# A change to a kernel

A Trainium2 kernel in raw Bass. Each change is traced through the code before it is run; then its result is given, and at the end why.

## The inputs

From the reference program:

~~~python
kernel_name = 'mk_gnn_resnorm_d2_gnn_r8_bd3a6d'
~~~

The reference program's inputs, by name, type and shape:

~~~text
x: float32 [12500, 32]
src: int32 [400000]
dst: int32 [400000]
edge_attr_2: float32 [400000, 2]
edge_attr_3: float32 [400000, 3]
edge_weight: float32 [400000]
L0_gnn_weight: float32 [9, 32, 32]
L0_gnn_root_w: float32 [32, 32]
L0_gnn_root_b: float32 [32]
L1_gnn_w1: float32 [1, 64]
L1_gnn_b1: float32 [64]
L1_gnn_w2: float32 [64, 384]
L1_gnn_b2: float32 [384]
~~~

## The kernel

This version passes the check below. Parts that the changes do not touch are left out, as marked.

~~~python
from contextlib import ExitStack
import concourse.bass as bass
from concourse import mybir
ALU = mybir.AluOpType
ACT = mybir.ActivationFunctionType
F32 = mybir.dt.float32
I32 = mybir.dt.int32
AX_X = mybir.AxisListType.X
P = 128
N = 12500
E = 400000
C = 32
T = E // P
G = 5
U = 5
B = T // (G * U)
TPP = 25
PL = T // TPP
WINDOW = 64
NP, NJ = 125, 100
TW = 6
HID = 64
R = 384
MUL = 8
ROW = 96
EPS = 1e-5
SLOTS = 3
CREDIT = U
SLOT = [u % SLOTS for u in range(U)]
AGO = [u - max(w for w in range(u - U, u) if SLOT[w % U] == SLOT[u]) for u in range(U)]
def back(g, u, k):
    return (g, u - k) if u >= k else (g - 1, u - k + U)
def place(g, u):
    return (g, u) if u < U else (g + 1, u - U)
def done(g, u):
    return g * U + (u + 1)
def freed(g, u):
    return g * U + (u - AGO[u] + 1 + CREDIT)
def filled(g, u, each):
    same = [w for w in range(U) if SLOT[w] == SLOT[u]]
    return g * (len(same) * each) + (same.index(u) + 1) * each
def build_program(nc, x, src, dst, edge_attr_2, edge_attr_3, edge_weight, weight0, root_w, root_b,
                  w1, b1, w2, b2, out):
    spans_dram = nc.dram_tensor("spans_dram", (PL, TW), F32).ap()
    table_dram = nc.dram_tensor("table_dram", (N, ROW), F32).ap()
    with ExitStack() as whole:
        def sbuf(name, shape, dtype=F32, scope=whole):
            return scope.enter_context(nc.sbuf_tensor(name, shape, dtype))
        keep = {
            "acc": sbuf("acc", [P, 12800]),
            "rel_t": sbuf("rel_t", [P, T]),
            "rho_t": sbuf("rho_t", [P, T, 3]),
            "nodes": sbuf("nodes", [P, NJ * C]),
            "ident": sbuf("ident", [P, P]),
            "iota": sbuf("iota", [P, WINDOW]),
            "window": sbuf("window", [P, WINDOW]),
            "level": sbuf("level", [48, C]),
            "share": sbuf("share", [48, 1]),
            "base_f": sbuf("base_f", [P, B * TW]),
            "base_now": sbuf("base_now", [1, B * TW]),
            "base_i": sbuf("base_i", [1, B * U], I32),
            "span_i": sbuf("span_i", [1, 1], I32),
            "idx": [sbuf("idx_a", [P, 3, G], I32), sbuf("idx_b", [P, 2, G], I32)],
        }
        spline_layer(nc, keep, x, src, dst, edge_attr_2, edge_attr_3, weight0, root_w, root_b, spans_dram, table_dram)
        tensor_edges(nc, keep, src, table_dram, edge_weight, w1, b1, w2, b2)
        tensor_nodes(nc, keep, out)
ROWSPLIT = ((0, 112), (112, NP))
EDGES = G * P
def unit_edges(array, i, u0, n):
    part = array[bass.ds(i * (U * EDGES) + u0 * EDGES, n * EDGES)]
    return part.rearrange("(u p j) -> p u j", u=n, j=G)
def unit_vectors(array, i, n):
    part = array[bass.ds(i * (U * EDGES), U * EDGES)]
    return part.rearrange("(u p j) c -> p u (j c)", u=U, j=G)
def load_passes(eng, keep):
    return eng.value_load(keep["span_i"][0:1, 0:1], min_val=0, max_val=N - 1) // WINDOW + 1
def start_passes(dve, keep, step, steps):
    dve.tensor_scalar(keep["window"][:, :], keep["iota"][:, :], -float(WINDOW), None, ALU.add)
    dve.tensor_scalar(keep["base_now"][:, :], keep["base_f"][0:1, :], -float(WINDOW), None, ALU.add).then_inc(step, 1)
    dve.wait_ge(step, steps + 1)
    return steps + 1
def next_pass(dve, keep, step, before):
    dve.tensor_scalar(keep["window"][:, :], keep["window"][:, :], float(WINDOW), None, ALU.add)
    dve.tensor_scalar(keep["base_now"][:, :], keep["base_now"][:, :], float(WINDOW), None, ALU.add).then_inc(step, 1)
    dve.wait_ge(step, before + 1)
    dve.tensor_scalar(keep["base_i"][:, :].rearrange("o (b u) -> o b u", u=U),
                      keep["base_now"][:, :].rearrange("o (b w) -> o b w", w=TW)[:, :, 0:U], float(N), None, ALU.min).then_inc(step, 1)
    dve.wait_ge(step, before + 2)
def load_offsets(nc, keep, first, n=U):
    row = keep["base_i"][0:1, bass.ds(first, n)]
    _, values = nc.values_load_multi_w_load_instructions(row, engines=(mybir.EngineType.DVE,), min_val=0, max_val=N,
                                                         skip_runtime_bounds_check_because="first destinations are node numbers, and clamped to N")
    return values
def load_indices(sp, src, idx, idx_landed, half, i):
    u0, n = ((0, 3), (3, 2))[half]
    sp.dma_start(idx[half][:, :, :], unit_edges(src, i, u0, n)).then_inc(idx_landed[half], 16)
def gather_unit(pool, table, idx, rows, width, u, gathers_begun, rows_landed):
    pool.sem_inc(gathers_begun, 1)
    for j in range(G):
        pool.indirect_dma_start(out=rows[u][:, j, 0:width], out_offset=None, in_=table,
                                in_offset=bass.IndirectOffsetOnAxis(ap=idx[u // 3][:, u % 3, j:j + 1], axis=0)
                                ).then_inc(rows_landed[u], 16)
PARTS = ((0, 10), (10, 20), (30, 20), (50, 20), (70, 20), (90, 10))
CHUNKS = len(PARTS)
Q = max(q for _, q in PARTS)
def part_of(nodes, n):
    q0, q = PARTS[n]
    return nodes[0:NP, q0 * C:(q0 + q) * C].rearrange("p (q c) -> p q c", c=C)
def variance(dve, square, var, link):
    link(dve.tensor_reduce(var, square, AX_X, ALU.add))
    return dve.tensor_scalar(var, var, 1.0 / C, EPS, ALU.mult, ALU.add)
def scale(dve, part, var, approx, half, link):
    link(dve.reciprocal(approx, approx))
    link(dve.tensor_tensor(half, approx, var, ALU.mult))
    link(dve.scalar_tensor_tensor(out=half, in0=half, scalar=-0.5, in1=approx, op0=ALU.mult, op1=ALU.mult))
    link(dve.scalar_tensor_tensor(out=var, in0=half, scalar=1.5, in1=approx, op0=ALU.add, op1=ALU.mult))
    return dve.tensor_tensor(part, part, var.unsqueeze(2).to_broadcast(list(part.shape)), ALU.mult)
def spline_layer(nc, keep, x, src, dst, edge_attr_2, edge_attr_3, weight0, root_w, root_b, spans_dram, table_dram):
    acc, rel_t, rho_t, nodes, ident, base_f, idx = (keep[k] for k in ("acc", "rel_t", "rho_t", "nodes", "ident", "base_f", "idx"))
    K = 9 * C
    CH = K // 3
    UG = U * G
    STEPS = 11
    HALF = 6400
    with ExitStack() as ctx:
        def sbuf(name, shape, dtype=F32):
            return ctx.enter_context(nc.sbuf_tensor(name, shape, dtype))
        def psum(name, shape):
            return ctx.enter_context(nc.psum_tensor(name, shape, F32))
        def ring(name, shape, dtype=F32, n=SLOTS):
            return [sbuf(f"{name}{k}", shape, dtype) for k in range(n)]
        def sem(name):
            return ctx.enter_context(nc.semaphore(name))
        rows = ring("rows", [P, G, C], n=U)
        spread = ring("spread", [P, G, K + 1])
        hot = ring("hot", [P, G, WINDOW])
        flat = ring("flat", [WINDOW, K + 1])
        sums = sbuf("sums", [CH + 1, 3, U * WINDOW])
        wk = sbuf("wk", [CH + 1, 3, C + 1])
        dst_s = sbuf("dst_s", [P, U, G], I32)
        pos_s = sbuf("pos_s", [P, U, G * 2])
        vec_s = sbuf("vec_s", [P, U, G * 3])
        factors = sbuf("factors", [P, UG, 6])
        square = sbuf("square", [P, UG, 3])
        length, near, fix = sbuf("length", [P, UG]), sbuf("near", [P, UG]), sbuf("fix", [P, UG])
        table = sbuf("table", [NP, NJ * ROW])
        dst_i = table[0:PL, 0:TPP * P].bitcast(I32)
        span5, spans, widest = sbuf("span5", [PL, U]), sbuf("spans", [PL, TW]), sbuf("widest", [1, 1])
        rw, rws = sbuf("rw", [P, P]), sbuf("rws", [P, P])
# ... lines 151 to 159 left out
        sums_ps = [sums_all[:, n, :] for n in range(SLOTS)]
        pair = psum("pair", [P, 2, 512])
        msg_ps, own_ps, side_ps = psum("msg_ps", [P, 512]), psum("own_ps", [P, 512]), psum("side_ps", [P, 512])
        x_ps, root_ps = [pair[:, n, :] for n in range(2)], [msg_ps, side_ps]
        fold_ps = [bank[:, 0:3 * WINDOW].rearrange("k (c w) -> k c w", c=3) for bank in (pair[:, 0, :], pair[:, 1, :], side_ps)]
        agg_ps = [pair, sums_all]
        window_ps = own_ps[:, 0:WINDOW]
        basis = [own_ps[:, WINDOW + n * 9 * G:WINDOW + (n + 1) * 9 * G].rearrange("e (t k) -> e t k", k=9) for n in range(SLOTS)]
        dst_landed, nodes_landed, rw_landed, bias_landed = sem("dst_landed"), sem("nodes_landed"), sem("rw_landed"), sem("bias_landed")
        ident_made, zeroed, spans_ready, spans_stored = sem("ident_made"), sem("zeroed"), sem("spans_ready"), sem("spans_stored")
        base_landed, span_ready, step, prep = sem("base_landed"), sem("span_ready"), sem("l0_step"), sem("prep")
        rw_turned, rw_ready, x_turned, x_copied = sem("rw_turned"), sem("rw_ready"), sem("x_turned"), sem("x_copied")
        root_ready, root_used = sem("root_ready"), sem("root_used")
        wk_landed, wk_ready = sem("wk_landed"), sem("wk_ready")
        idx_landed = [sem("l0_idx_a_landed"), sem("l0_idx_b_landed")]
        gathers_begun, window_ready, stream_landed, drained = sem("l0_gathers_begun"), sem("l0_window_ready"), sem("stream_landed"), sem("drained")
        rows_landed = [sem(f"l0_rows_landed{n}") for n in range(U)]
        basis_ready, spread_ready, hot_ready, near_ready = sem("basis_ready"), sem("spread_ready"), sem("l0_hot_ready"), sem("near_ready")
        summed, sums_ready, msg_ready, added = sem("summed"), sem("sums_ready"), sem("l0_msg_ready"), sem("l0_added")
        flat_ready, folded, folds_begun = sem("flat_ready"), sem("folded"), sem("folds_begun")
        agg_turned, agg_used, centred, squared = sem("agg_turned"), sem("agg_used"), sem("centred"), sem("squared")
        var_ready, root_taken, normal, table_ready = sem("var_ready"), sem("root_taken"), sem("normal"), sem("table_ready")
        table_stored, adds_done, normal_step = sem("table_stored"), sem("adds_done"), sem("normal_step")
        acc_zeroed = sem("acc_zeroed")
        block = ctx.enter_context(nc.Block())
        GROUPS = [(n, min(4, (NJ - n) // 4)) for n in range(0, NJ, 16)]
        @block.sync
        def _(sp):
            for h in range(2):
                load_indices(sp, src, idx, idx_landed, h, 0)
            by_batch = dst.rearrange("(p f) -> p f", p=PL)
            by_node = x.rearrange("(p j) c -> p (j c)", p=NP)
            for lo, hi in ROWSPLIT:
                sp.dma_start(dst_i[lo:hi, :], by_batch[lo:hi, :]).then_inc(dst_landed, 16)
            sp.wait_ge(zeroed, 1)
            for q in range(4):
                sp.dma_start(rws[q * C:(q + 1) * C, q * C:(q + 1) * C], root_w).then_inc(rw_landed, 16)
            sp.dma_start(bias[:, :, :], root_b.rearrange("(o p c) -> o p c", o=1, p=1).to_broadcast([1, 4, C])).then_inc(bias_landed, 16)
            for lo, hi in ROWSPLIT:
                sp.dma_start(nodes[lo:hi, :], by_node[lo:hi, :]).then_inc(nodes_landed, 16)
            for c in range(3):
                sp.dma_start(wk[0:CH, c, 0:C], weight0[3 * c:3 * c + 3].rearrange("k i o -> (k i) o")).then_inc(wk_landed, 16)
            def load_streams(i):
                sp.dma_start(dst_s[:, :, :], unit_edges(dst, i, 0, U)).then_inc(stream_landed, 16)
                sp.dma_start(pos_s[:, :, :], unit_vectors(edge_attr_2, i, 2)).then_inc(stream_landed, 16)
                sp.dma_start(vec_s[:, :, :], unit_vectors(edge_attr_3, i, 3)).then_inc(stream_landed, 16)
            load_streams(0)
            sp.wait_ge(spans_ready, 1)
            sp.dma_start(spans_dram, spans[:, :]).then_inc(spans_stored, 16)
            sp.wait_ge(spans_stored, 16)
            sp.dma_start(base_f[:, :], spans_dram.rearrange("(o b) w -> o (b w)", o=1).to_broadcast([P, B * TW])).then_inc(base_landed, 16)
            sp.wait_ge(span_ready, 1)
            passes = load_passes(sp, keep)
            with sp.Fori(0, passes) as p:
                def body(i, after):
                    g = p * B + i
                    for h, (u0, u1) in enumerate(((0, 3), (3, U))):
                        for u in range(u0, u1):
                            sp.wait_ge(rows_landed[u], g * (16 * G) + 16 * G)
                        load_indices(sp, src, idx, idx_landed, h, after)
                with sp.Fori(0, B - 1) as i:
                    body(i, i + 1)
                body(B - 1, 0)
            for h in range(2):
                sp.wait_ge(idx_landed[h], passes * (B * 16) + 16)
            sp.wait_ge(stream_landed, passes * (B * 48) + 48)
            for u in range(U):
                sp.wait_ge(rows_landed[u], passes * (B * 16 * G) + 16 * G)
            sp.sem_inc(drained, 1)
            by_node = table_dram.rearrange("(p j) w -> p (j w)", p=NP)
            for n, (q0, q) in enumerate(PARTS):
                cols = slice(q0 * ROW, (q0 + q) * ROW)
                sp.wait_ge(table_ready, n + 1)
                for lo, hi in ROWSPLIT:
                    sp.dma_start(by_node[lo:hi, cols], table[lo:hi, cols]).then_inc(table_stored, 16)
            sp.wait_ge(table_stored, 32 * CHUNKS)
        @block.gpsimd
        def _(pool):
            pool.memset(ident[:, :], 0.0).then_inc(ident_made, 1)
            pool.wait_ge(ident_made, 1)
            pool.affine_select(out=ident[:, :], in_=ident[:, :], compare_op=ALU.not_equal, fill=1.0, base=0,
                               pattern=[[-1, P]], channel_multiplier=1).then_inc(ident_made, 1)
            pool.iota(keep["iota"][:, :], [[1, WINDOW]], base=0, channel_multiplier=0,
                      allow_small_or_imprecise_dtypes=True).then_inc(ident_made, 1)
            for u in range(U):
                if u in (0, 3):
                    pool.wait_ge(idx_landed[u // 3], 16)
                gather_unit(pool, x, idx, rows, C, u, gathers_begun, rows_landed)
            pool.wait_ge(span_ready, 1)
            passes = load_passes(pool, keep)
            with pool.Fori(0, passes) as p:
                with pool.Fori(0, B) as i:
                    g = p * B + i
                    for u in range(U):
                        pool.wait_ge(spread_ready, done(g, u))
                        if u in (0, 3):
                            pool.wait_ge(idx_landed[u // 3], g * 16 + 32)
                        gather_unit(pool, x, idx, rows, C, u, gathers_begun, rows_landed)
        @block.vector
        def _(dve):
            steps = [0]
            def link(ins):
                steps[0] += 1
                ins.then_inc(step, 1)
                dve.wait_ge(step, steps[0])
            dve.memset(rws[:, :], 0.0)
            link(dve.memset(wk[:, :, :], 0.0))
            dve.memset(wk[CH:CH + 1, 2, C:C + 1], 1.0).then_inc(wk_ready, 1)
            dve.sem_inc(zeroed, 1)
            dve.memset(ones[:, :], 1.0).then_inc(rw_ready, 1)
            for n in range(SLOTS):
                dve.memset(spread[n][:, :, K:K + 1], 1.0)
            dve.memset(acc[0:C + 1, 0:HALF], 0.0).then_inc(acc_zeroed, 1)
            dve.wait_ge(rw_turned, 1)
            dve.wait_ge(ident_made, 3)
            blocks = rw[:, :].rearrange("p (q c) -> p q c", c=C)
            link(dve.tensor_tensor(rw[:, :], x_ps[0][:, 0:P], ident[:, :], ALU.add))
            link(dve.tensor_reduce(mid_r[:, :], blocks, AX_X, ALU.add))
            link(dve.tensor_scalar(mid_r[:, :], mid_r[:, :], 1.0 / C, None, ALU.mult))
            dve.tensor_tensor(blocks, blocks, mid_r[:, :].unsqueeze(2).to_broadcast([P, 4, C]), ALU.subtract).then_inc(rw_ready, 1)
            dve.wait_ge(bias_landed, 16)
            link(dve.tensor_reduce(mid_b[:, :], bias[:, 0, :], AX_X, ALU.add))
            link(dve.tensor_scalar(mid_b[:, :], mid_b[:, :], 1.0 / C, None, ALU.mult))
            dve.tensor_tensor(bias[:, :, :], bias[:, :, :], mid_b[:, :].unsqueeze(2).to_broadcast([1, 4, C]), ALU.subtract).then_inc(rw_ready, 1)
            dve.wait_ge(dst_landed, 32)
            by_unit = dst_i.rearrange("p (u e) -> p u e", e=EDGES)
            dve.tensor_reduce(spans[:, 0:U], by_unit, AX_X, ALU.min)
            link(dve.tensor_reduce(span5[:, :], by_unit, AX_X, ALU.max))
            link(dve.tensor_tensor(span5[:, :], span5[:, :], spans[:, 0:U], ALU.subtract))
            dve.tensor_reduce(spans[:, U:U + 1], span5[:, :], AX_X, ALU.max).then_inc(spans_ready, 1)
            dve.wait_ge(spans_ready, 1)
            dve.memset(table[:, :], 0.0)
            dve.wait_ge(wk_landed, 48)
            link(dve.tensor_reduce(mid_w[:, :], wk[0:CH, :, 0:C], AX_X, ALU.add))
            link(dve.tensor_scalar(mid_w[:, :], mid_w[:, :], 1.0 / C, None, ALU.mult))
            dve.tensor_tensor(wk[0:CH, :, 0:C], wk[0:CH, :, 0:C], mid_w[:, :].unsqueeze(2).to_broadcast([CH, 3, C]), ALU.subtract).then_inc(wk_ready, 1)
            dve.wait_ge(base_landed, 16)
# ... lines 297 to 300 left out
            dve.wait_ge(span_ready, 1)
            passes = load_passes(dve, keep)
            def prepare(g, i):
                def chain(ins, k):
                    ins.then_inc(prep, 1)
                    dve.wait_ge(prep, g * STEPS + k)
                tiles = bass.ds(i * UG, UG)
                rel = rel_t[:, tiles].rearrange("e (u j) -> e u j", j=G)
                pos = pos_s[:, :, :].rearrange("e u (j c) -> e (u j) c", c=2)
# ... lines 310 to 314 left out
                chain(dve.tensor_scalar(pos, pos, 0.0, 1.0, ALU.max, ALU.min), 1)
                dve.tensor_tensor(rel, rel, base_f[:, bass.ds(i * TW, U)].unsqueeze(2).to_broadcast([P, U, G]), ALU.subtract)
                dve.tensor_reduce(length[:, :], square[:, :, :], AX_X, ALU.add)
                chain(dve.tensor_scalar(pos, pos, 2.0, -1.0, ALU.mult, ALU.add), 2)
                dve.tensor_scalar(f[:, :, :, 0], pos, -1.0, 0.0, ALU.mult, ALU.max)
                chain(dve.tensor_scalar(f[:, :, :, 2], pos, 0.0, None, ALU.max), 3)
                chain(dve.tensor_tensor(f[:, :, :, 1], f[:, :, :, 0], f[:, :, :, 2], ALU.add), 4)
                chain(dve.tensor_scalar(f[:, :, :, 1], f[:, :, :, 1], -1.0, 1.0, ALU.mult, ALU.add), 5)
            def directions(g, i):
                def chain(ins, k):
                    ins.then_inc(prep, 1)
                    dve.wait_ge(prep, g * STEPS + k)
                vec = vec_s[:, :, :].rearrange("e u (j c) -> e (u j) c", c=3)
                rho = rho_t[:, bass.ds(i * UG, UG), :]
                dve.wait_ge(near_ready, g + 1)
                chain(dve.reciprocal(near[:, :], near[:, :]), 6)
                chain(dve.tensor_tensor(fix[:, :], near[:, :], near[:, :], ALU.mult), 7)
                chain(dve.tensor_tensor(fix[:, :], fix[:, :], length[:, :], ALU.mult), 8)
                chain(dve.tensor_scalar(fix[:, :], fix[:, :], -0.5, 1.5, ALU.mult, ALU.add), 9)
                chain(dve.tensor_tensor(fix[:, :], near[:, :], fix[:, :], ALU.mult), 10)
                dve.tensor_tensor(rho[:, :, 0:2], vec[:, :, 1:3], fix[:, :].unsqueeze(2).to_broadcast([P, UG, 2]), ALU.mult)
                dve.tensor_tensor(rho[:, :, 2], vec[:, :, 0], fix[:, :], ALU.mult).then_inc(prep, 1)
            def build(g, i, u):
                s = SLOT[u]
                f = factors[:, u * G:(u + 1) * G, :]
                dve.wait_ge(summed, freed(g, u))
                dve.tensor_tensor(basis[s].rearrange("e t (a b) -> e t a b", b=3),
                                  f[:, :, 0:3].unsqueeze(3).to_broadcast([P, G, 3, 3]),
                                  f[:, :, 3:6].unsqueeze(2).to_broadcast([P, G, 3, 3]), ALU.mult).then_inc(basis_ready, 1)
                dve.tensor_tensor(hot[s][:, :, :], window_ps.unsqueeze(1).to_broadcast([P, G, WINDOW]),
                                  rel_t[:, bass.ds(i * UG + u * G, G)].unsqueeze(2).to_broadcast([P, G, WINDOW]), ALU.is_equal
                                  ).then_inc(hot_ready, 1)
                dve.wait_ge(basis_ready, done(g, u))
                dve.wait_ge(rows_landed[u], g * (16 * G) + 16 * G)
                dve.tensor_tensor(spread[s][:, :, 0:K].rearrange("e t (k c) -> e t k c", c=C),
                                  basis[s].unsqueeze(3).to_broadcast([P, G, 9, C]),
                                  rows[u][:, :, :].unsqueeze(2).to_broadcast([P, G, 9, C]), ALU.mult).then_inc(spread_ready, 1)
            def add(g, u, offset):
                dve.wait_ge(msg_ready, g + 2)
                dve.wait_ge(added, g * U + (u + CREDIT))
                at = acc[0:C + 1, bass.ds(offset, WINDOW)]
                dve.tensor_tensor(at, at, msg_ps[0:C + 1, u * WINDOW:(u + 1) * WINDOW], ALU.add).then_inc(added, 1)
            dve.sem_inc(summed, CREDIT)
            dve.sem_inc(msg_ready, 1)
            dve.sem_inc(added, CREDIT)
            LAG = 2
            with dve.Fori(0, passes) as p:
                next_pass(dve, keep, step, p * 2 + steps[0])
                dve.tensor_copy(window_ps, keep["window"][:, :]).then_inc(window_ready, 1)
                dve.wait_ge(window_ready, p + 1)
                prepare(p * B, 0)
                for u in range(LAG):
                    build(p * B, 0, u)
                directions(p * B, 0)
                def body(i, first, last):
                    g = p * B + i
                    if not first:
                        offsets = load_offsets(nc, keep, (i - 1) * U)
                    for u in range(U):
                        if u + LAG < U:
                            build(g, i, u + LAG)
                        elif not last:
                            if u + LAG == U:
                                prepare(g + 1, i + 1)
                            build(g + 1, i + 1, u + LAG - U)
                            if u + LAG == U:
                                directions(g + 1, i + 1)
                        if not first:
                            for w in ((), (0,), (1,), (2,), (3, 4))[u]:
                                add(g - 1, w, offsets[w])
                body(0, True, False)
                dve.wait_ge(acc_zeroed, 2)
                with dve.Fori(1, B - 1) as i:
                    body(i, False, False)
                body(B - 1, False, True)
                ends = load_offsets(nc, keep, (B - 1) * U)
                for u in range(U):
                    add(p * B + (B - 1), u, ends[u])
            linked = [0]
            def link_n(ins):
                linked[0] += 1
                ins.then_inc(normal_step, 1)
                dve.wait_ge(normal_step, linked[0])
            for n in range(CHUNKS + 2):
                if n < CHUNKS:
# ... lines 400 to 402 left out
                    dve.wait_ge(agg_turned, n + 1)
                    link_n(dve.tensor_scalar(some, agg[:, :, :, C], 1.0, None, ALU.max))
                    link_n(dve.reciprocal(some, some))
                    dve.tensor_tensor(own.rearrange("p (h q) c -> p h q c", h=2), agg[:, :, :, 0:C],
# ... lines 407 to 420 left out
        def _(pe):
# ... lines 422 to 446 left out
            pe.wait_ge(wk_ready, 2)
            pe.sem_inc(folded, CREDIT)
            pe.wait_ge(span_ready, 1)
            passes = load_passes(pe, keep)
            def sum_edges(g, u):
                s = SLOT[u]
                pe.wait_ge(hot_ready, done(g, u))
                pe.wait_ge(spread_ready, done(g, u))
                pe.wait_ge(flat_ready, freed(g, u))
                for j in range(G):
                    last = pe.matmul(sums_ps[s][0:WINDOW, 0:K + 1], hot[s][:, j, :], spread[s][:, j, :], start=(j == 0), stop=(j == G - 1))
                last.then_inc(summed, 1)
            def fold(g, u):
                pe.wait_ge(flat_ready, done(g, u) + CREDIT)
                pe.wait_ge(sums_ready, freed(g, u))
                pe.sem_inc(folds_begun, 1)
                for c in range(3):
                    last = pe.transpose(fold_ps[SLOT[u]][0:CH + 1, c, :], flat[SLOT[u]][:, c * CH:c * CH + CH + 1], ident[0:WINDOW, 0:WINDOW])
                last.then_inc(folded, 1)
            def weigh(g):
                pe.wait_ge(sums_ready, done(g, U - 1) + CREDIT)
                pe.wait_ge(added, g * U + CREDIT)
                for c in range(3):
                    m = CH + (c == 2)
                    last = pe.matmul(msg_ps[0:C + 1, 0:U * WINDOW], wk[0:m, c, :], sums[0:m, c, :], start=(c == 0), stop=(c == 2))
                last.then_inc(msg_ready, 1)
            with pe.Fori(0, passes) as p:
                sum_edges(p * B, 0)
                def body(i, first, last):
                    g = p * B + i
                    for u in range(1, U):
                        sum_edges(g, u)
                        if u == 1 and not first:
                            weigh(g - 1)
                        fold(g, u - 1)
                    if not last:
                        sum_edges(g + 1, 0)
                    fold(g, U - 1)
                    if last:
                        weigh(g)
                body(0, True, False)
                with pe.Fori(1, B - 1) as i:
                    body(i, False, False)
                body(B - 1, False, True)
            pe.wait_ge(added, passes * (B * U) + CREDIT)
            pe.sem_inc(adds_done, 1)
            for n, (q0, qn) in enumerate(PARTS):
# ... lines 494 to 502 left out
        def _(act):
# ... lines 504 to 519 left out
            passes = load_passes(act, keep)
            def load_streams(g, after):
                act.wait_ge(prep, g * STEPS + STEPS)
                act.dma_start(dst_s[:, :, :], unit_edges(dst, after, 0, U)).then_inc(stream_landed, 16)
                act.dma_start(pos_s[:, :, :], unit_vectors(edge_attr_2, after, 2)).then_inc(stream_landed, 16)
                act.dma_start(vec_s[:, :, :], unit_vectors(edge_attr_3, after, 3)).then_inc(stream_landed, 16)
            def lengths(g):
                act.wait_ge(prep, g * STEPS + 2)
                act.activation(near[:, :], length[:, :], ACT.Sqrt).then_inc(near_ready, 1)
            with act.Fori(0, passes) as p:
                lengths(p * B)
                def flatten(g, u):
                    act.wait_ge(summed, done(g, u) + CREDIT)
                    act.wait_ge(folded, freed(g, u))
                    act.activation(flat[SLOT[u]][:, :], sums_ps[SLOT[u]][0:WINDOW, 0:K + 1], ACT.Copy).then_inc(flat_ready, 1)
                def collect(g, u):
                    act.wait_ge(folded, done(g, u) + CREDIT)
                    act.wait_ge(msg_ready, g + 1)
                    act.activation(sums[:, :, u * WINDOW:(u + 1) * WINDOW], fold_ps[SLOT[u]][0:CH + 1, :, :], ACT.Copy).then_inc(sums_ready, 1)
                flatten(p * B, 0)
                def body(i, last):
                    g = p * B + i
                    for u in range(1, U):
                        flatten(g, u)
                        collect(g, u - 1)
                        if u == 1:
                            load_streams(g, 0 if last else i + 1)
                        if u == 3 and not last:
                            lengths(g + 1)
                    if not last:
                        flatten(g + 1, 0)
                    collect(g, U - 1)
# ... lines 552 to 573 left out
def tensor_edges(nc, keep, src, table_dram, edge_weight, w1, b1, w2, b2):
    acc, rel_t, rho_t, ident, idx = keep["acc"], keep["rel_t"], keep["rho_t"], keep["ident"], keep["idx"]
    c00, c01, c10 = 0.25, 0.25, (3.0 / 32.0) ** 0.5
    k0, k1, k2 = (1.0 / 32.0) ** 0.5, 3.0 ** 0.5 / 8.0, 0.375
    RA = 16 * 16
    OUTS = 16 + 3 * MUL
    I17 = 17
    HALF = 16 * I17
    X, Y = 3, G - 3
    with ExitStack() as ctx:
        def sbuf(name, shape, dtype=F32):
            return ctx.enter_context(nc.sbuf_tensor(name, shape, dtype))
        def ring(name, shape, dtype=F32):
            return [sbuf(f"{name}{n}", shape, dtype) for n in range(SLOTS)]
        def psum(name, shape):
            return ctx.enter_context(nc.psum_tensor(name, shape, F32))
        def sem(name):
            return ctx.enter_context(nc.semaphore(name))
        rows = [sbuf(f"rows1_{n}", [P, G, ROW]) for n in range(U)]
        dist_ab = sbuf("dist_ab", [P, 3 * G * P])
        DIST = ((0, 3), (3, U))
# ... lines 595 to 608 left out
        TURN = 320
        gathers_begun = sem("l1_gathers_begun")
        step, w_landed, w_zero, w_ready = sem("l1_step"), sem("w_landed"), sem("w_zero"), sem("w_ready")
        rows_landed = [sem(f"l1_rows_landed{n}") for n in range(U)]
        idx_landed, indices_done = [sem("l1_idx_a_landed"), sem("l1_idx_b_landed")], sem("l1_indices_done")
# ... lines 614 to 624 left out
        def load_dist(eng, i, h):
            u0, u1 = DIST[h]
            part = edge_weight[bass.ds(i * (U * G * P) + u0 * G * P, (u1 - u0) * G * P)]
            eng.dma_start(dist_ab[HID * h:HID * (h + 1), 0:(u1 - u0) * G * P],
                          part.rearrange("(o e) -> o e", o=1).to_broadcast([HID, (u1 - u0) * G * P])
                          ).then_inc(dist_landed[h], 16)
        @block.sync
        def _(sp):
            for h in range(2):
                sp.sem_inc(idx_landed[h], 16)
            for h in range(2):
                load_dist(sp, 0, h)
            sp.dma_start(w2raw[0:HID, :], w2).then_inc(w_landed, 16)
            sp.dma_start(w2raw[HID:HID + 1, :], b2.rearrange("(o r) -> o r", o=1)).then_inc(w_landed, 16)
            for h in range(2):
                sp.dma_start(w1c[HID * h:HID * (h + 1), :], w1.rearrange("o h -> h o")).then_inc(w_landed, 16)
                sp.dma_start(b1c[HID * h:HID * (h + 1), :], b1.rearrange("(h o) -> h o", o=1)).then_inc(w_landed, 16)
            passes = load_passes(sp, keep)
            with sp.Fori(0, passes) as p:
                def body(i, after):
                    g = p * B + i
                    for h, (u0, u1) in enumerate(DIST):
                        for u in range(u0, u1):
                            sp.wait_ge(rows_landed[u], (g + 1) * (16 * G))
                        load_indices(sp, src, idx, idx_landed, h, after)
                with sp.Fori(0, B - 1) as i:
                    body(i, i + 1)
                body(B - 1, 0)
            for h in range(2):
                sp.wait_ge(idx_landed[h], passes * (B * 16) + 16)
            sp.sem_inc(indices_done, 1)
        @block.gpsimd
        def _(pool):
            pool.sem_inc(prods_ready[1], CREDIT)
            passes = load_passes(pool, keep)
            with pool.Fori(0, passes) as p:
                with pool.Fori(0, B) as i:
                    g = p * B + i
                    for u in range(U):
                        pool.wait_ge(prods_ready[1], g * U + (u - U + 1 + CREDIT))
                        if u in (0, 3):
                            pool.wait_ge(idx_landed[u // 3], (g + 1) * 16)
                        gather_unit(pool, table_dram, idx, rows, ROW, u, gathers_begun, rows_landed)
        @block.scalar
        def _(act):
            act.activation(acc[0:48, 6400:], ident[0:48, 64:65].to_broadcast([48, 6400]), ACT.Copy).then_inc(acc_clear, 1)
            act.wait_ge(w_landed, 96)
            act.sem_inc(hidden_ready, CREDIT)
            passes = load_passes(act, keep)
            with act.Fori(0, passes) as p:
                act.wait_ge(window_ready, p + 2)
                def body(i, after):
                    g = p * B + i
                    for u in range(U):
                        s = SLOT[u]
                        tiles = bass.ds(i * (U * G) + u * G, G)
                        act.wait_ge(full_ready, freed(g, u))
                        act.activation(rho5[s][:, :, 0:3], rho_t[:, tiles, :], ACT.Copy)
                        act.activation(rho5[s][:, :, 3:5], rho_t[:, tiles, 0:2], ACT.Copy).then_inc(rho_ready, 1)
                        h = 0 if u < DIST[0][1] else 1
                        act.wait_ge(dist_landed[h], (g + 1) * 16)
                        act.wait_ge(radial_ready[1], freed(g, u))
                        act.activation(hidden[s][0:HID, :].rearrange("h (j p) -> h j p", p=P), dist[u].rearrange("h (p j) -> h j p", j=G), ACT.Relu, bias=b1c[HID * h:HID * (h + 1), 0:1],
                                       scale=w1c[HID * h:HID * (h + 1), 0:1]
                                       ).then_inc(hidden_ready, 1)
                        act.wait_ge(summed, freed(g, u))
                        for j in range(G):
                            last = act.activation(hot[s][:, j, :], keep["window"][:, :], ACT.Abs,
                                                  bias=rel_t[:, bass.ds(i * (U * G) + (u * G + j), 1)], scale=-1.0)
                        last.then_inc(apart_ready, 1)
                        act.wait_ge(apart_ready, done(g, u))
                        act.activation(hot[s][:, :, :], hot[s][:, :, :], ACT.Relu, bias=one[:, 0:1], scale=-1.0).then_inc(hot_ready, 1)
                        if u + 1 in (DIST[0][1], DIST[1][1]):
                            act.wait_ge(hidden_ready, done(g, u) + CREDIT)
                            load_dist(act, after, h)
                with act.Fori(0, B - 1) as i:
                    body(i, i + 1)
                body(B - 1, 0)
            for h in range(2):
                act.wait_ge(dist_landed[h], passes * (B * 16) + 16)
            act.sem_inc(dists_done, 1)
        @block.tensor
        def _(pe):
            pe.wait_ge(w_ready, 1)
            pe.sem_inc(radial_ready[1], CREDIT)
            passes = load_passes(pe, keep)
            def radials(g, u):
                s = SLOT[u]
                pe.wait_ge(hidden_ready, done(g, u) + CREDIT)
                for h, (j0, tiles) in enumerate(((0, X), (X, Y))):
                    pe.wait_ge(prods_ready[h], g * U + (u + CREDIT))
                    for j in range(tiles):
                        last = pe.matmul(radial[h][:, j, 0:R], hidden[s][:, (j0 + j) * P:(j0 + j + 1) * P], w2p[:, :],
                                         start=True, stop=True)
                    last.then_inc(radial_ready[h], 1)
            def sum_edges(g, u):
                s = SLOT[u]
                pe.wait_ge(full_ready, done(g, u) + CREDIT)
                pe.wait_ge(hot_ready, done(g, u))
                pe.wait_ge(added, freed(g, u))
                for j in range(G):
                    for k in range(2):
                        last = pe.matmul(sums_ps[s][k * WINDOW:(k + 1) * WINDOW, 0:HALF], hot[s][:, j, :],
                                         prods[s][:, j, MUL + 16 * k:MUL + 16 * (k + 1), :].rearrange("e o i -> e (o i)"),
                                         start=(j == 0), stop=(j == G - 1))
                last.then_inc(summed, 1)
            def turn(g, u):
                s = SLOT[u]
                pe.wait_ge(red_ready, done(g, u))
                for k in range(2):
                    last = pe.matmul(sums_ps[s][k * 32:(k + 1) * 32, TURN:TURN + WINDOW], red[s][:, :], ident[:, k * WINDOW:(k + 1) * WINDOW],
                                     start=True, stop=True)
                last.then_inc(turned, 1)
            with pe.Fori(0, passes) as p:
                radials(p * B, 0)
                def body(i, first, last):
                    g = p * B + i
                    for u in range(U):
                        if u + 1 < U:
                            radials(g, u + 1)
                        elif not last:
                            radials(g + 1, 0)
                        sum_edges(g, u)
                        if u >= 1 or not first:
                            turn(*back(g, u, 1))
                    if last:
                        turn(g, U - 1)
                body(0, True, False)
                with pe.Fori(1, B - 1) as i:
                    body(i, False, False)
                body(B - 1, False, True)
        @block.vector
        def _(dve):
# ... lines 758 to 767 left out
            used = ident[0:48, 0:64].rearrange("k (h w) -> k h w", w=32)[:, :, 0:16]
            dve.tensor_reduce(keep["share"][:, :], used, mybir.AxisListType.XY, ALU.add).then_inc(level_step, 1)
            dve.wait_ge(level_step, 1)
            dve.tensor_scalar(keep["share"][:, :], keep["share"][:, :], -1.0 / C, None, ALU.mult).then_inc(level_step, 1)
            dve.wait_ge(level_step, 2)
            dve.tensor_scalar(keep["level"][:, :].rearrange("k (h w) -> k h w", w=16), used, keep["share"][:, 0:1], None, ALU.add)
            K = HID + 1
# ... lines 775 to 782 left out
            dve.tensor_scalar(pb[:, :, MUL:16], r11[:, :, :, 1], k1, None, ALU.mult)
            dve.tensor_scalar(pb[:, :, 0:MUL], r11[:, :, :, 2], -k2 / 3.0, None, ALU.mult).then_inc(w_zero, 1)
            dve.wait_ge(w_zero, SLOTS + 2)
            dve.scalar_tensor_tensor(out=pb[:, :, 0:MUL], in0=r11[:, :, :, 0], scalar=k0, in1=pb[:, :, 0:MUL], op0=ALU.mult,
# ... lines 787 to 793 left out
            VEC = [P, G, 3, MUL]
            def inputs_a(g, i, u):
                s = SLOT[u]
                tiles = bass.ds(i * (U * G) + u * G, G)
                comp = rows[u][:, :, :].rearrange("e t (k w) -> e t k w", w=16)
                dve.wait_ge(rho_ready, done(g, u))
                dve.wait_ge(rows_landed[u], (g + 1) * (16 * G))
                dve.tensor_tensor(dots[:, :, :, :], comp[:, :, 1:4, 0:MUL], rho5[s][:, :, 0:3].unsqueeze(3).to_broadcast(VEC), ALU.mult
                                  ).then_inc(dots_ready, 1)
                dve.tensor_tensor(turn_a[:, :, :, :], comp[:, :, 3:6, 0:MUL], rho5[s][:, :, 1:4].unsqueeze(3).to_broadcast(VEC), ALU.mult)
                dve.tensor_tensor(turn_b[:, :, :, :], comp[:, :, 2:5, 0:MUL], rho5[s][:, :, 2:5].unsqueeze(3).to_broadcast(VEC), ALU.mult
                                  ).then_inc(turns_ready, 1)
            def inputs_b(g, u):
                s = SLOT[u]
                comp = rows[u][:, :, :].rearrange("e t (k w) -> e t k w", w=16)
                dve.wait_ge(dots_ready, done(g, u))
                dve.tensor_reduce(comp[:, :, 0, MUL:16], dots[:, :, :, :].rearrange("e t o v -> e t v o"), AX_X, ALU.add)
                dve.wait_ge(turns_ready, done(g, u))
                dve.tensor_tensor(comp[:, :, 1:4, MUL:16], turn_a[:, :, :, :], turn_b[:, :, :, :], ALU.subtract).then_inc(inputs_ready, 1)
            def products(g, u, h, first_of=None):
                s = SLOT[u]
                j0, tiles = ((0, X), (X, Y))[h]
                if h == 0:
                    dve.wait_ge(inputs_ready, done(g, u))
                    dve.wait_ge(summed, freed(g, u))
                dve.wait_ge(radial_ready[h], done(g, u) + (CREDIT if h else 0))
                comp = rows[u][:, j0:j0 + tiles, :].rearrange("e t (k w) -> e t k w", w=16)
                ra = radial[h][:, :, 0:RA].rearrange("e t (o i) -> e t o i", i=16)
# ... lines 822 to 829 left out
            def reduce_along(g, u):
                for h in range(2):
                    dve.wait_ge(prods_ready[h], done(g, u) + CREDIT)
                dve.tensor_reduce(along[:, :, :], prods[SLOT[u]][:, :, 0:MUL, 0:16], AX_X, ALU.add).then_inc(along_ready, 1)
            def spread_along(g, u):
                s = SLOT[u]
                VEC3 = [P, G, MUL, 3]
                dve.wait_ge(along_ready, done(g, u))
                dve.tensor_tensor(prods[s][:, :, 16:OUTS, 16].rearrange("e t (u o) -> e t u o", o=3),
                                  along[:, :, :].unsqueeze(3).to_broadcast(VEC3),
                                  rho5[s][:, :, 0:3].unsqueeze(2).to_broadcast(VEC3), ALU.mult).then_inc(full_ready, 1)
            def reduce_sums(g, u):
                s = SLOT[u]
                dve.wait_ge(summed, done(g, u) + CREDIT)
                dve.tensor_reduce(red[s][:, 0:16], sums_ps[s][:, 0:HALF].rearrange("w (o i) -> w o i", i=I17), AX_X, ALU.add
                                  ).then_inc(red_ready, 1)
            def add(g, u, offset):
                dve.wait_ge(turned, done(g, u))
                dve.wait_ge(added, g * U + (u + CREDIT))
                at = acc[0:48, bass.ds(offset, WINDOW)]
                dve.tensor_tensor(at, at, sums_ps[SLOT[u]][0:48, TURN:TURN + WINDOW], ALU.add).then_inc(added, 1)
            with dve.Fori(0, passes) as p:
                next_pass(dve, keep, step, p * 2 + steps)
                dve.sem_inc(window_ready, 1)
                inputs_a(p * B, 0, 0)
                inputs_b(p * B, 0)
                def body(i, first, last):
                    g = p * B + i
                    for u in range(U):
                        if not last or u + 1 < U:
                            gn, un = place(g, u + 1)
                            i_n = place(i, u + 1)[0]
                            ahead = True
                        else:
                            ahead = False
                        offset = products(g, u, 0, i * U + (u - 2) if u >= 2 or not first else None)
                        if ahead:
                            inputs_a(gn, i_n, un)
                        products(g, u, 1)
                        if ahead:
                            inputs_b(gn, un)
                        reduce_along(g, u)
                        if u >= 1 or not first:
                            reduce_sums(*back(g, u, 1))
                        spread_along(g, u)
                        if u >= 2 or not first:
                            add(*back(g, u, 2), offset)
                    if last:
                        ends = load_offsets(nc, keep, B * U - 2, 2)
                        reduce_sums(g, U - 1)
                        add(g, U - 2, ends[0])
                        add(g, U - 1, ends[1])
# ... lines 882 to 886 left out
def tensor_nodes(nc, keep, out):
    acc, nodes, level = keep["acc"], keep["nodes"], keep["level"]
    with ExitStack() as ctx:
        def ring(name, shape):
            return [ctx.enter_context(nc.sbuf_tensor(f"{name}{k}", shape, F32)) for k in range(2)]
        def sem(name):
            return ctx.enter_context(nc.semaphore(name))
        agg_ps = [ctx.enter_context(nc.psum_tensor(f"agg1_ps{n}", [P, 2, 512], F32)) for n in range(2)]
# ... lines 895 to 899 left out
        def _(pe):
            for n, (q0, qn) in enumerate(PARTS):
                if n >= 2:
                    pe.wait_ge(centred, n - 1)
                for q in range(qn):
                    h, at = q // (qn // 2), (q % (qn // 2)) * C
                    j = q0 + q
                    last = pe.matmul(agg_ps[n % 2][0:NP, h, at:at + C], acc[0:48, j:j + NJ * (NP - 1) + 1:NJ], level[:, :],
                                     start=True, stop=True)
                last.then_inc(turned, 1)
        @block.vector
        def _(dve):
            steps = [0]
            def link(ins):
                steps[0] += 1
                ins.then_inc(step, 1)
                dve.wait_ge(step, steps[0])
            for n in range(CHUNKS + 2):
                if n < CHUNKS:
                    q = PARTS[n][1]
                    agg = agg_ps[n % 2][0:NP, :, 0:(q // 2) * C].rearrange("p h (q c) -> p h q c", c=C)
                    part = part_of(nodes, n).rearrange("p (h q) c -> p h q c", h=2)
                    dve.wait_ge(turned, n + 1)
                    dve.tensor_tensor(part, part, agg, ALU.add).then_inc(centred, 1)
                if 1 <= n <= CHUNKS:
                    b, q = (n - 1) % 2, PARTS[n - 1][1]
                    if n >= 3:
                        dve.wait_ge(result, n - 2)
                    dve.wait_ge(squared, n)
                    variance(dve, sq[b][:, 0:q, :], var[b][:, 0:q], link).then_inc(var_ready, 1)
                if n >= 2:
                    b, q = n % 2, PARTS[n - 2][1]
                    dve.wait_ge(root_taken, n - 1)
                    scale(dve, part_of(nodes, n - 2), var[b][:, 0:q], rootv[b][:, 0:q], mean[b][:, 0:q], link).then_inc(result, 1)
        @block.scalar
        def _(act):
            for n in range(CHUNKS + 1):
                if n < CHUNKS:
                    act.wait_ge(centred, n + 1)
                    act.activation(sq[n % 2][:, 0:PARTS[n][1], :], part_of(nodes, n), ACT.Square).then_inc(squared, 1)
                if n >= 1:
                    b, q = (n - 1) % 2, PARTS[n - 1][1]
                    act.wait_ge(var_ready, n)
                    act.activation(rootv[b][:, 0:q], var[b][:, 0:q], ACT.Sqrt).then_inc(root_taken, 1)
        @block.sync
        def _(sp):
            by_node = out.rearrange("(p j) c -> p (j c)", p=NP)
            for n, (q0, q) in enumerate(PARTS):
                cols = slice(q0 * C, (q0 + q) * C)
                sp.wait_ge(result, n + 1)
                for lo, hi in ROWSPLIT:
                    sp.dma_start(by_node[lo:hi, cols], nodes[lo:hi, cols]).then_inc(stored, 16)
            sp.wait_ge(stored, 32 * CHUNKS)
_INS = ["x", "src", "dst", "edge_attr_2", "edge_attr_3", "edge_weight", "L0_gnn_weight", "L0_gnn_root_w", "L0_gnn_root_b",
        "L1_gnn_w1", "L1_gnn_b1", "L1_gnn_w2", "L1_gnn_b2"]
def kernel(**inputs):
# ... lines 956 to 961 left out
    for name in _INS:
        a = _np.ascontiguousarray(inputs[name])
        arrays[f"in_{name}"] = a
        args.append(nc.dram_tensor(f"in_{name}", a.shape, _mybir.dt.from_np(a.dtype), kind="ExternalInput").ap())
    result = nc.dram_tensor("out", (N, C), _mybir.dt.float32, kind="ExternalOutput").ap()
# ... lines 967 to 970 left out
~~~

## The check

Each version is built for the chip and then run in the instruction-level simulator with its race detector on. The run must end, and the outputs must be finite and agree with the reference within bounds. A version can fail by a data race, a semaphore race, a deadlock, NaN or inf, wrong values, a read of memory that it has not written, or a refusal by the build. The simulator fills memory that was never written with NaN and refuses most reads of bytes that still belong to an earlier tile. The race detector takes semaphore waits and drains, with what follows from them, as order. Queue order serves between TensorE's matmuls and transposes, except in the row-tile case below; on another engine it does not order a compute instruction's write after an earlier compute instruction's read, whatever the distance. It also counts as data races, when nothing orders them, two engines on one PSUM bank and 32-partition quadrant, reads included; two matmuls from different row tiles of one tiling mode into one bank and quadrant; and two Pool instructions in which different Q7 cores both read or both write the same 16 partitions, the cores being counted from each operand's start partition. A wait on an engine's compute instruction covers its earlier compute instructions. Most reads of SBUF or PSUM bytes last written under another tensor's name are refused, padding included.

## Change 1, to the kernel above

~~~diff
--- before.py
+++ after.py
@@ -55,6 +55,7 @@
             "iota": sbuf("iota", [P, WINDOW]),
             "window": sbuf("window", [P, WINDOW]),
             "level": sbuf("level", [48, C]),
+            "hand": sbuf("hand", [1, HAND * G], I32),
             "share": sbuf("share", [48, 1]),
             "base_f": sbuf("base_f", [P, B * TW]),
             "base_now": sbuf("base_now", [1, B * TW]),
@@ -95,12 +96,25 @@
 def load_indices(sp, src, idx, idx_landed, half, i):
     u0, n = ((0, 3), (3, 2))[half]
     sp.dma_start(idx[half][:, :, :], unit_edges(src, i, u0, n)).then_inc(idx_landed[half], 16)
-def gather_unit(pool, table, idx, rows, width, u, gathers_begun, rows_landed):
+def gather_unit(pool, table, idx, rows, width, u, gathers_begun, rows_landed, n=P):
     pool.sem_inc(gathers_begun, 1)
     for j in range(G):
-        pool.indirect_dma_start(out=rows[u][:, j, 0:width], out_offset=None, in_=table,
-                                in_offset=bass.IndirectOffsetOnAxis(ap=idx[u // 3][:, u % 3, j:j + 1], axis=0)
+        pool.indirect_dma_start(out=rows[u][0:n, j, 0:width], out_offset=None, in_=table,
+                                in_offset=bass.IndirectOffsetOnAxis(ap=idx[u // 3][0:n, u % 3, j:j + 1], axis=0)
                                 ).then_inc(rows_landed[u], 16)
+HAND = 8
+HU = U - 1
+PAIRS = HAND // 2
+def load_hand(sp, src, hand, hand_listed, i):
+    part = src[bass.ds(i * (U * EDGES) + (HU * EDGES + (P - HAND) * G), HAND * G)]
+    sp.dma_start(hand[:, :], part.rearrange("(o e) -> o e", o=1)).then_inc(hand_listed, 16)
+def fetch_by_hand(nc, sp, table, hand, rows, width, hand_landed, lanes):
+    for m in range(*lanes):
+        _, at = nc.values_load_multi_w_load_instructions(hand[0:1, m * G:(m + 1) * G], engines=(mybir.EngineType.SP,), min_val=0, max_val=N - 1,
+                                                         skip_runtime_bounds_check_because="sources are node numbers, under N by the definition of the graph")
+        lane = P - HAND + m
+        for j in range(G):
+            sp.dma_start(rows[HU][lane:lane + 1, j, 0:width], table[bass.ds(at[j], 1), :]).then_inc(hand_landed[m // 2], 16)
 PARTS = ((0, 10), (10, 20), (30, 20), (50, 20), (70, 20), (90, 10))
 CHUNKS = len(PARTS)
 Q = max(q for _, q in PARTS)
@@ -181,6 +195,7 @@
         var_ready, root_taken, normal, table_ready = sem("var_ready"), sem("root_taken"), sem("normal"), sem("table_ready")
         table_stored, adds_done, normal_step = sem("table_stored"), sem("adds_done"), sem("normal_step")
         acc_zeroed = sem("acc_zeroed")
+        hand_begun, hand_listed, hand_landed = sem("hand_begun"), sem("hand_listed"), [sem(f"hand_landed{n}") for n in range(PAIRS)]
         block = ctx.enter_context(nc.Block())
         GROUPS = [(n, min(4, (NJ - n) // 4)) for n in range(0, NJ, 16)]
         @block.sync
@@ -210,21 +225,44 @@
             sp.dma_start(base_f[:, :], spans_dram.rearrange("(o b) w -> o (b w)", o=1).to_broadcast([P, B * TW])).then_inc(base_landed, 16)
             sp.wait_ge(span_ready, 1)
             passes = load_passes(sp, keep)
+            for n in range(PAIRS):
+                sp.sem_inc(hand_landed[n], 32 * G)
+            for u in range(3):
+                sp.wait_ge(rows_landed[u], 16 * G)
+            load_indices(sp, src, idx, idx_landed, 0, 1)
             with sp.Fori(0, passes) as p:
-                def body(i, after):
+                def body(i, after, later):
                     g = p * B + i
-                    for h, (u0, u1) in enumerate(((0, 3), (3, U))):
-                        for u in range(u0, u1):
-                            sp.wait_ge(rows_landed[u], g * (16 * G) + 16 * G)
-                        load_indices(sp, src, idx, idx_landed, h, after)
-                with sp.Fori(0, B - 1) as i:
-                    body(i, i + 1)
-                body(B - 1, 0)
-            for h in range(2):
-                sp.wait_ge(idx_landed[h], passes * (B * 16) + 16)
+                    for u in range(3, U):
+                        sp.wait_ge(rows_landed[u], g * (16 * G) + 16 * G)
+                    sp.sem_inc(hand_begun, 1)
+                    load_indices(sp, src, idx, idx_landed, 1, after)
+                    load_hand(sp, src, keep["hand"], hand_listed, after)
+                    sp.wait_ge(spread_ready, done(g, HU))
+                    sp.sem_inc(hand_begun, 1)
+                    sp.wait_ge(hand_listed, g * 16 + 16)
+                    sp.sem_inc(hand_begun, 1)
+                    fetch_by_hand(nc, sp, x, keep["hand"], rows, C, hand_landed, (0, HAND // 2))
+                    for u in range(3):
+                        sp.wait_ge(rows_landed[u], g * (16 * G) + 32 * G)
+                    sp.sem_inc(hand_begun, 1)
+                    load_indices(sp, src, idx, idx_landed, 0, later)
+                    fetch_by_hand(nc, sp, x, keep["hand"], rows, C, hand_landed, (HAND // 2, HAND))
+                with sp.Fori(0, B - 2) as i:
+                    body(i, i + 1, i + 2)
+                body(B - 2, B - 1, 0)
+                body(B - 1, 0, 1)
+            sp.wait_ge(idx_landed[0], passes * (B * 16) + 32)
+            sp.sem_inc(hand_begun, 1)
+            load_indices(sp, src, idx, idx_landed, 0, 0)
+            sp.wait_ge(idx_landed[0], passes * (B * 16) + 48)
+            sp.sem_inc(hand_begun, 1)
+            sp.wait_ge(idx_landed[1], passes * (B * 16) + 16)
             sp.wait_ge(stream_landed, passes * (B * 48) + 48)
             for u in range(U):
                 sp.wait_ge(rows_landed[u], passes * (B * 16 * G) + 16 * G)
+            for n in range(PAIRS):
+                sp.wait_ge(hand_landed[n], passes * (B * 32 * G) + 32 * G)
             sp.sem_inc(drained, 1)
             by_node = table_dram.rearrange("(p j) w -> p (j w)", p=NP)
             for n, (q0, q) in enumerate(PARTS):
@@ -254,7 +292,7 @@
                         pool.wait_ge(spread_ready, done(g, u))
                         if u in (0, 3):
                             pool.wait_ge(idx_landed[u // 3], g * 16 + 32)
-                        gather_unit(pool, x, idx, rows, C, u, gathers_begun, rows_landed)
+                        gather_unit(pool, x, idx, rows, C, u, gathers_begun, rows_landed, P - HAND if u == HU else P)
         @block.vector
         def _(dve):
             steps = [0]
@@ -346,6 +384,9 @@
                                   ).then_inc(hot_ready, 1)
                 dve.wait_ge(basis_ready, done(g, u))
                 dve.wait_ge(rows_landed[u], g * (16 * G) + 16 * G)
+                if u == HU:
+                    for n in range(PAIRS):
+                        dve.wait_ge(hand_landed[n], g * (32 * G) + 32 * G)
                 dve.tensor_tensor(spread[s][:, :, 0:K].rearrange("e t (k c) -> e t k c", c=C),
                                   basis[s].unsqueeze(3).to_broadcast([P, G, 9, C]),
                                   rows[u][:, :, :].unsqueeze(2).to_broadcast([P, G, 9, C]), ALU.mult).then_inc(spread_ready, 1)
~~~

### Trace

1. The diff, hunk by hunk.
   - `keep` gains `"hand"`, [1, 40] int32, 160 bytes.
   - `gather_unit` gets `n=P`; both `rows[u]` and the offsets are cut to `0:n`.
   - New are `HAND = 8`, `HU = 4`, `PAIRS = 4`, `load_hand` (a DMA from `src` into `hand`) and `fetch_by_hand` (register loads of `hand` on SP, then one-row DMAs into `rows[4]` lanes 120..127).
   - Six semaphores are added: `hand_begun`, `hand_listed`, four `hand_landed`.
   - The SP loop of the spline layer is rewritten: `idx[0]` is loaded one batch earlier, hand fetches are added, the tail reloads `idx[0]`.
   - The Pool loop gathers 120 lanes for unit 4.
   - `build` waits on the four `hand_landed` when `u == HU`.

2. Names and shapes. `HAND` is read inside `build_program`, which runs after the module has been executed, so the later definition serves. `hand[0:1, m*5:(m+1)*5]` gives five values. The destination `rows[4][lane:lane+1, j, 0:32]` and source `x[ds(at[j], 1), :]` are both [1, 32] fp32. Both sides are SBUF or DRAM, and SP may issue a plain DMA. At m=7 the lane is 127, the last one.

3. Do the hand indices name the right edges? `unit_edges` places edge `i*3200 + u*640 + p*5 + j` at partition p. `load_hand` starts at `i*3200 + 4*640 + 600`, which is p=120, and runs 40 elements. Element `m*5+j` is lane 120+m, column j. The mapping agrees.

4. The counts of `idx_landed[0]`. SP loads batch 0 (16). Before the loop it waits for `rows_landed[0..2]` at 80 and loads batch 1 (32). Body g then adds 16 each, to 48 after body 0. Pool trip g waits `g*16 + 32`: trip 0 needs 32 and gathers batch 1; trip 1 needs 48, loaded in body 0 with `later = 2`; trip 123 reads batch 124, loaded in body 122 (the last loop trip, `i+2 = 124`); trip 124 reads batch 0, loaded by `body(B - 2, B - 1, 0)`. Body 124 loads batch 1, right for the next pass's trip 0. The content is right in every trip.

5. Can a later load overwrite `idx[0]` under a gather, or meet a Pool wait early? The load in body g follows `rows_landed[u] >= g*80 + 160` for u in 0..2. Those are the completed gathers of Pool trip g, the last readers, and they follow Pool's own wait. Every count is a full multiple, as the Trainium skill's DMA page demands for "all data landed". This closes.

6. `idx[1]`: body g waits `rows_landed[3]` and `[4]` at `g*80 + 80`, the gathers of trip g-1, then loads `after`, reaching `g*16 + 32`. Pool trip g wants that at u=3. At the end it holds batch 0.

7. The end of the layer. `idx[0]` holds batch 1 after the last body, but the tensor layer starts from batch 0 with a credit of 16. The tail waits `passes*B*16 + 32`, which is the total so far, loads batch 0, and waits `+ 48`. The layer is left with batch 0 in both halves, landed.

8. `hand_landed` arithmetic. Lanes 2n and 2n+1 each bring 5 DMAs of 16: 160 = `32 * G` per trip. SP grants 160 at the start, because batch 0 of unit 4 was gathered whole by Pool's first `gather_unit` with `n=P`. `build(0, 0, 4)` waits 160 and is met by the credit. At g=1 it waits 320, met only when all ten DMAs of body 0 have landed. Body g's DMAs follow `spread_ready >= g*5 + 5`, which follows the earlier wait in DVE, so no later increment can stand in for a missing one. One pass ends at 20160. The drain asks for `passes*(125*160) + 160`, the exact total.

9. `rows[4]` itself. Readers: the `spread` multiply of `build(g, i, 4)`. Writers: Pool's gather into lanes 0..119 after `spread_ready >= done(g, 4)`, and SP's DMAs into 120..127 after the same value. They touch disjoint partitions. The first full gather is ordered before the hand writes through `rows_landed[4]`, the multiply, and `spread_ready`. All 128 lanes are written before each read; nothing is left stale.

10. Can the new SP order close a cycle? Body g blocks on `spread_ready done(g, 4)`. That needs `build(g, i, 4)`: the gathers of Pool trip g-1 and the hand fetch of body g-1, already issued. Next it blocks on `rows_landed[0..2]` of trip g, which needs `idx[0]` from body g-1 and `spread_ready done(g, 0..2)`, both earlier. Pool at u=3 needs `idx[1]`, loaded at the head of body g. DVE's build of unit 4 comes at u=2 of its body, after `add(g-1, 0)`, whose `weigh(g-1)` does not depend on SP's later steps. At g=0 the first `build` calls rest on the initial gathers. No cycle.

11. The `hand` buffer. Read after write: `load_hand` in body g brings `hand_listed` to `(g+1)*16`, and SP waits `g*16 + 16` before the first register load. Write after read: body g+1 issues `load_hand` after only `rows_landed[3..4]` at `(g+1)*80 + 80`, which are Pool gathers of trip g. No semaphore runs from the second half's register loads to that wait; `hand_landed` returns to SP only through `spread_ready done(g+1, 4)`, after `load_hand`. Is the write then unordered? The reads are register loads of the SP sequencer, and the DMAs before it, `table[bass.ds(at[j], 1), :]`, use those very registers on the same sequencer. They cannot issue until the loads have delivered, and `load_hand` is issued by that sequencer after them. So the bytes are consumed before the write is even issued. How the detector counts a register read against its own sequencer's later DMA stays a residual risk; the Trainium skill does not say.

12. Registers and space. Forty values per body, in three body copies, are loaded on SP five at a time and dropped after use. The builder's allocation lies in the left-out part of `kernel`, so it is not judged. Growth of 160 bytes is small, and six semaphores are few against the 256 on the core, of which some are reserved.

13. Tensor layer: `gather_unit` there takes `n=P`, unchanged. `hand` is not touched.

14. Weighing. Counts, contents and waits agree at first, middle and last trips. The riskiest new access is the reload of `hand`, closed by the register dependence of `table[bass.ds(at[j], 1), :]`; if that is not taken as order, a data race would come first. The forecast is a pass, with that reservation.

Verdict before the run: it passes the check (chance of passing: 63 in 100).

### Result

The version passed the check. It also gave the right result on a Trainium2 chip.

## Why change 1 passed

A near version failed with a data race:

~~~text
RaceCondition: Single-core race (core 0)
WRITE(idx_a) without proper synchronization with prior op WRITE(idx_a) that updates l0_idx_a_landed to 2032, but this WRITE only waited on l0_idx_a_landed >= 2016. Both are SDMA packets (numbered per (queue, engine) ring, over the whole run, in the order their producers registered them): prior is packets on HWDGE queue of SP (qSPDynamicHW) engines 0,1,2,3,4,5,6,7,8,9,10,11,12,13,14,15 (#5374 on engine 0); current is packets on HWDGE queue of SP (qSPDynamicHW) engines 0,1,2,3,4,5,6,7,8,9,10,11,12,13,14,15 (#5395 on engine 0): same ring (engine 0), but no packet from #5374 up to (not including)  [cut]
[cut]
~~~

From that version to this one:

~~~diff
--- before.py
+++ after.py
@@ -236,7 +236,9 @@
                     for u in range(3, U):
                         sp.wait_ge(rows_landed[u], g * (16 * G) + 16 * G)
+                    sp.sem_inc(hand_begun, 1)
                     load_indices(sp, src, idx, idx_landed, 1, after)
                     load_hand(sp, src, keep["hand"], hand_listed, after)
                     sp.wait_ge(spread_ready, done(g, HU))
+                    sp.sem_inc(hand_begun, 1)
                     sp.wait_ge(hand_listed, g * 16 + 16)
                     sp.sem_inc(hand_begun, 1)
@@ -251,6 +253,9 @@
                 body(B - 2, B - 1, 0)
                 body(B - 1, 0, 1)
+            sp.wait_ge(idx_landed[0], passes * (B * 16) + 32)
+            sp.sem_inc(hand_begun, 1)
             load_indices(sp, src, idx, idx_landed, 0, 0)
             sp.wait_ge(idx_landed[0], passes * (B * 16) + 48)
+            sp.sem_inc(hand_begun, 1)
             sp.wait_ge(idx_landed[1], passes * (B * 16) + 16)
             sp.wait_ge(stream_landed, passes * (B * 48) + 48)
~~~

The weakest place is the tail of SP's loop. `body(B - 1, 0, 1)` loads batch 1 into `idx[0]`, and the tail then reloads batch 0 into the same bytes. No gather in this layer stands between the two writes when the last pass ends.

The counts for one pass: two loads before the loop and 125 in it bring `l0_idx_a_landed` to 32 + 2000 = 2032. The only earlier order reaching SP is Pool's last wait, `g * 16 + 32` at g = 124, which is 2016, passed on through `rows_landed`. These are the message's two numbers, for `idx_a` and the SP queue. The passing line `sp.wait_ge(idx_landed[0], passes * (B * 16) + 32)` asks for exactly 2032; the near version lacks it.

The rule is in the message and on the Trainium skill's DMA page: DMAs on one queue are not ordered in completion, and only the full semaphore count shows that the data landed. Inside the loop each reload follows gathers whose Pool wait covered the previous load. The kernel before the change ended on batch 0 and needed no tail reload. The message does not bear on the other added `sem_inc` lines; their effect alone is not run.

The trace in hindsight. The forecast was right. Step 7 decided it: it recounted the tail wait as "the total so far", which is the 2032 that the near version did not await, though it never said that two writes of `idx[0]` stand back to back there. Step 5 gives the order that covers each load inside the loop. Step 14 ranks the `hand` reload as riskiest, while the near version's race lay in `idx_a`. Step 11 rested on a guess about register reads and the sequencer's later DMA; the simulator's pass shows that the detector accepts it, and the run on a chip gave the right result. Step 12 left the register allocation to unseen lines; the build accepted it.

To carry over. When a change prefetches a buffer further ahead and adds a closing reload, check that the reload waits for the full count of the last prefetch, since a DMA queue does not order two writes and no reader may stand between them.
